# A change to a kernel

A Trainium2 kernel in Tile for eight cores. Each change is traced through the code before it is run; then its result is given, and at the end why.

## The inputs

From the reference program:

~~~python
kernel_name = 'mk_adj_ffn_d1_adj_r2_4bbfc5'
~~~

The reference program's inputs, by name, type and shape, before any split over the cores:

~~~text
x: bfloat16 [10000, 128]
adj: bfloat16 [10000, 10000]
L0_gnn_item_feat: bfloat16 [10000, 128]
L0_gnn_W_item: bfloat16 [128, 128]
L0_gnn_b_item: bfloat16 [128]
L0_gnn_W_user: bfloat16 [128, 128]
L0_gnn_b_user: bfloat16 [128]
L0_ffn_gate_w: bfloat16 [128, 8]
L0_ffn_gate_b: bfloat16 [8]
L0_ffn_w1: bfloat16 [8, 128, 512]
L0_ffn_b1: bfloat16 [8, 512]
L0_ffn_w2: bfloat16 [8, 512, 128]
L0_ffn_b2: bfloat16 [8, 128]
~~~

## The kernel

This version passes the check below. Parts that the changes do not touch are left out, as marked.

~~~python
import numpy as np
from contextlib import ExitStack
import concourse.bass as bass
import concourse.tile as tile
from concourse import mybir, masks
BF = mybir.dt.bfloat16
F32 = mybir.dt.float32
U32 = mybir.dt.uint32
I32 = mybir.dt.int32
ALU = mybir.AluOpType
ACTF = mybir.ActivationFunctionType
AX = mybir.AxisListType
N = 10000
D = 128
E = 8
F = 512
NB = 39
QW = NB * 64
TW = N - 4 * QW
CAP = 1563
S = 10
SIZES = [128] * 8 + [113] * 2
PB = [(0, 13), (13, 13), (26, 13)]
CHUNKS = [[8], [9]]
SPARSE = [[0, 1, 2, 3], [4, 5, 6, 7]]
NBK = 11
def input_shard_spec():
    return {}
def kernel(tc, ins, outs):
    nc = tc.nc
# ... lines 31 to 40 left out
    with es:
# ... lines 42 to 48 left out
        psz = ent(tc.psum_pool(name="psz", bufs=2))
        pse = ent(tc.psum_pool(name="pse", bufs=2))
        psh = ent(tc.psum_pool(name="psh", bufs=2))
        psy_p = ent(tc.psum_pool(name="psy", bufs=2))
        def rowbase(pid, s):
            if s < 8:
                return pid * 256 + (s // 2) * 2048
            return pid * 226 + 8192
        MS = tc.manual_schedule()
        MS.__enter__()
        item_sb = const.tile([128, NB, 2, 130], BF, name="item_sb")
        RAW = {}
        def load_item(j):
            b0, nb = PB[j]
            st = rawp.tile([128, 13 * 256], BF, name="ist", tag="raw")
            stv = st[:].rearrange("p (b f) -> p b f", f=256)
            for a in range(4):
                src = item[a * QW + 64 * b0 : a * QW + 64 * (b0 + nb), :].rearrange("(b r t) d -> r b (t d)", r=32, t=2)
                nc.sync.dma_start(out=stv[32 * a : 32 * a + 32, :, :], in_=src)
            IST[j] = stv
        IST = {}
        def copy_item(j):
            b0, nb = PB[j]
            nc.vector.tensor_copy(item_sb[:, b0 : b0 + nb, :, 0:128], IST[j].rearrange("p b (t d) -> p b t d", t=2))
        def load_adj(s, j):
            b0, nb = PB[j]
            R = SIZES[s]
            raw = rawp.tile([128, 4, 832], BF, name="raw", tag="raw")
            base = rowbase(pid_s, s)
            if R < 128:
                nc.gpsimd.memset(raw[:, 3, :].bitcast(F32), 0.0)
            for a in range(4):
                c0 = a * QW + 64 * b0
                if R == 128:
                    nc.sync.dma_start(
                        out=raw[32 * a : 32 * a + 32, :, :],
                        in_=adj[bass.ds(base, 256), c0 : c0 + 64 * nb].rearrange("(g c k) f -> k c g f", g=4, k=2)[s % 2],
                    )
                else:
                    nc.sync.dma_start(
                        out=raw[32 * a : 32 * a + 32, 0:3, :],
                        in_=adj[bass.ds(base, 192), c0 : c0 + 64 * nb].rearrange("(g c k) f -> k c g f", g=3, k=2)[s % 2],
                    )
                    nc.sync.dma_start(
                        out=raw[32 * a : 32 * a + 17, 3, :],
                        in_=adj[bass.ds(base + 192, 34), c0 : c0 + 64 * nb].rearrange("(c k) f -> k c f", k=2)[s % 2],
                    )
            RAW[s, j] = raw
        TT = {}
        def transp(s, j, half):
            b0, nb = PB[j]
            if half == 0:
                TT[s, j] = tp.tile([128, nb, 128, 2], BF, name="T")
            T = TT[s, j]
            g0 = 2 * half
            Tf = T[:].rearrange("p b c t -> p (b c t)").bitcast(F32).rearrange("p (b g c) -> p g b c", g=4, c=32)
            nc.vector.transpose(
                Tf[:, g0 : g0 + 2], RAW[s, j][:, g0 : g0 + 2, :].bitcast(F32).rearrange("p g (b r) -> p g b r", r=32)
            )
        wu_raw = const.tile([128, 128], BF, name="wu_raw")
        nc.gpsimd.dma_start(out=wu_raw[:], in_=ins["L0_gnn_W_user"][:, :])
        xs = const.tile([128, S, D], BF, name="xs")
# ... lines 111 to 115 left out
        wi_raw = const.tile([128, 128], BF, name="wi_raw")
        nc.gpsimd.dma_start(out=wi_raw[:], in_=ins["L0_gnn_W_item"][:, :])
        bub = const.tile([128, 2, 128], BF, name="bub")
        nc.gpsimd.dma_start(out=bub[:, 0, :], in_=ins["L0_gnn_b_user"][None, :].to_broadcast([128, 128]))
        nc.gpsimd.dma_start(out=bub[:, 1, :], in_=ins["L0_gnn_b_item"][None, :].to_broadcast([128, 128]))
        nc.gpsimd.dma_start(
            out=xs[:113, 8:10, :], in_=x[bass.ds(pid_g * 226 + 8192, 226), :].rearrange("(p k) d -> p k d", k=2)
        )
        idf = const.tile([128, 128], F32, name="idf")
        masks.make_identity(nc, idf[:])
        idb = const.tile([128, 128], BF, name="idb")
        nc.vector.tensor_copy(idb[:], idf[:])
        nc.gpsimd.memset(item_sb[:, :, :, 128:129], 1.0)
        mhalf = const.tile([128, 1], F32, name="mhalf")
        nc.gpsimd.memset(mhalf[:], -0.5)
        item_tail = const.tile([TW, 130], BF, name="item_tail")
        nc.gpsimd.memset(item_tail[:, 128:129], 1.0)
        nc.gpsimd.dma_start(out=item_tail[:, 0:128], in_=item[4 * QW : N, :])
        atail = const.tile([128, S, TW], BF, name="atail")
# ... lines 135 to 142 left out
        zrow = const.tile([1, 512], BF, name="zrow")
        nc.gpsimd.memset(zrow[:], 0.0)
        iota8 = const.tile([128, 8], F32, name="iota8")
        nc.gpsimd.iota(iota8[:], pattern=[[1, 8]], base=0, channel_multiplier=0, allow_small_or_imprecise_dtypes=True)
        gw_r = const.tile([128, 8], BF, name="gw_r")
        gb_r = const.tile([128, 8], BF, name="gb_r")
        b1r = const.tile([8, 512], BF, name="b1r")
        b2r = const.tile([8, 128], BF, name="b2r")
        mask_lt = const.tile([8, 128], F32, name="mask_lt")
        ones_bb = const.tile([128, 128], BF, name="ones_bb")
        thr = const.tile([128, 4], F32, name="thr")
        iotab = const.tile([128, NBK], F32, name="iotab")
        lt8 = const.tile([128, 8, 8], F32, name="lt8")
        b2w = const.tile([1, 8, 128], BF, name="b2w")
        xl = const.tile([128, NBK, 128], BF, name="xl")
        zx = xl[:].rearrange("p b d -> p (b d)")
        Xs = nc.dram_tensor("xs_rows", [128 * NBK, 128], BF)
        Ys = nc.dram_tensor("ys_rows", [128 * NBK, 128], F32)
        gwf = const.tile([128, 8], F32, name="gwf")
        gbf = const.tile([128, 8], F32, name="gbf")
        triu = const.tile([128, 128], BF, name="triu")
        triu_s = const.tile([128, 128], BF, name="triu_s")
        ones_b = const.tile([128, 1], BF, name="ones_b")
        ones_b1 = const.tile([1, 128], BF, name="ones_b1")
        ones_f = const.tile([8, 128], F32, name="ones_f")
        def late_consts():
            nc.gpsimd.dma_start(out=gw_r[:], in_=ins["L0_ffn_gate_w"][:, :])
            nc.gpsimd.dma_start(out=gb_r[:], in_=ins["L0_ffn_gate_b"][None, :].to_broadcast([128, 8]))
            nc.gpsimd.dma_start(out=b1r[:], in_=ins["L0_ffn_b1"][:, :])
            nc.gpsimd.dma_start(out=b2r[:], in_=ins["L0_ffn_b2"][:, :])
            nc.gpsimd.dma_start(out=mask_lt[:], in_=lt_d[bass.ds(pid_g * 8, 8), :])
            nc.gpsimd.memset(triu[:], 1.0)
            nc.gpsimd.affine_select(triu[:], triu[:], pattern=[[1, 128]], compare_op=ALU.is_ge, fill=0.0, base=0, channel_multiplier=-1)
            nc.gpsimd.tensor_tensor(out=triu_s[:], in0=triu[:], in1=idb[:], op=ALU.subtract)
            nc.gpsimd.memset(ones_b[:], 1.0)
            nc.gpsimd.memset(ones_b1[:], 1.0)
            nc.gpsimd.memset(ones_f[:], 1.0)
            nc.gpsimd.memset(ones_bb[:], 1.0)
            nc.gpsimd.iota(thr[:], pattern=[[128, 4]], base=0, channel_multiplier=0, allow_small_or_imprecise_dtypes=True)
            nc.gpsimd.iota(iotab[:], pattern=[[1, NBK]], base=0, channel_multiplier=0, allow_small_or_imprecise_dtypes=True)
            nc.gpsimd.memset(lt8[:], 1.0)
            nc.gpsimd.affine_select(lt8[:], lt8[:], pattern=[[1, 8], [-1, 8]], compare_op=ALU.is_gt, fill=0.0, base=0, channel_multiplier=0)
            nc.gpsimd.dma_start(out=b2w[:], in_=ins["L0_ffn_b2"][None, :, :])
            nc.gpsimd.memset(zx.bitcast(F32), 0.0)
            nc.gpsimd.dma_start(out=Xs[:, :].rearrange("(p b) d -> p (b d)", p=128), in_=zx)
            nc.gpsimd.tensor_copy(gwf[:], gw_r[:])
            nc.gpsimd.tensor_copy(gbf[:], gb_r[:])
        wiT = const.tile([128, 128], F32, name="wiT")
        wuT = const.tile([128, 128], F32, name="wuT")
        bif = const.tile([128, 128], F32, name="bif")
        userB = const.tile([128, S, D], F32, name="userB")
        yv = const.tile([128, S, D], F32, name="yv")
        atT = const.tile([TW, S, 128], BF, name="atT")
        def wprep(raw_w, dst):
            pt = pse.tile([128, 128], BF, name="pt", tag="pse")
            nc.tensor.transpose(pt[:], raw_w[:], idb[:])
            nc.scalar.copy(dst[:], pt[:])
        xnp = const.tile([128, 8, D], BF, name="xnp")
        rs0 = const.tile([128, S], F32, name="rs0")
        mv0 = const.tile([128, S, 2], F32, name="mv0")
        def user_ln(a, b):
            for s in range(a, b):
                st = work.tile([128, 6], F32, name="st")
                nc.vector.bn_stats(st[:], xs[:, s, :])
                nc.vector.bn_aggr(mv0[:, s, :], st[:])
            n = b - a
            nc.gpsimd.tensor_scalar_add(rs0[:, a:b], mv0[:, a:b, 1], 1e-5)
            nc.gpsimd.tensor_tensor(out=rs0[:, a:b], in0=rs0[:, a:b], in1=mhalf[:].to_broadcast([128, n]), op=ALU.pow)
        def user_xn(a, b):
            for s in range(a, b):
                nc.vector.tensor_scalar(yv[:, s, :], xs[:, s, :], mv0[:, s, 0:1], rs0[:, s : s + 1], op0=ALU.subtract, op1=ALU.mult)
        def user_t(a, b):
            n = b - a
            pt = psh.tile([128, 512], F32, name="ptx", tag="psh")
            for s in range(a, b):
                nc.tensor.transpose(pt[:, 128 * (s - a) : 128 * (s - a) + 128], yv[:, s, :], idf[:])
            xuT = hp.tile([128, 512], F32, name="xuT", tag="h")
            nc.scalar.copy(xuT[:, : 128 * n], pt[:, : 128 * n])
            return xuT
        def user_mm(a, b, xuT):
            n = b - a
            pu = psh.tile([128, 512], F32, name="pu", tag="psh")
            for s in range(a, b):
                k = 128 * (s - a)
                nc.tensor.matmul(pu[:, k : k + 128], lhsT=xuT[:, k : k + 128], rhs=wuT[:], start=True, stop=True)
            nc.vector.tensor_tensor(
                out=userB[:, a:b, :],
                in0=pu[:, : 128 * n].rearrange("p (s d) -> p s d", d=128),
                in1=bub[:, 0:1, :].to_broadcast([128, n, 128]),
                op=ALU.add,
            )
        def tails(a, b):
            ptb = pse.tile([TW, 5, 128], BF, name="ptb", tag="pse")
            for s in range(a, b):
                nc.tensor.transpose(ptb[:, s - a, : SIZES[s]], atail[: SIZES[s], s, :], idb[: SIZES[s], : SIZES[s]])
            if b == S:
                nc.scalar.copy(atT[:, a:8, :], ptb[:, : 8 - a, :])
                nc.scalar.copy(atT[:, 8:S, :113], ptb[:, 8 - a : S - a, :113])
            else:
                nc.scalar.copy(atT[:, a:b, :], ptb[:])
        x1 = const.tile([128, S, D], F32, name="x1")
        prb = const.tile([128, S], F32, name="prb")
        oh = const.tile([128, S, 8], BF, name="oh")
        ohf = const.tile([128, S, 8], F32, name="ohf")
        nc.gpsimd.memset(oh[:, 8:10, :], 0.0)
        nc.gpsimd.memset(ohf[:, 8:10, :], 0.0)
        nc.gpsimd.memset(prb[:, 8:10], 1.0)
        nc.gpsimd.memset(x1[:, 8:10, :], 0.0)
        w1 = const.tile([128, E, F], BF, name="w1")
        w2 = const.tile([128, E, 4, D], BF, name="w2")
        b1T = const.tile([128, 8, 4], F32, name="b1T")
        corr_h = const.tile([8, 128], BF, name="corr_h")
        corr_l = const.tile([8, 128], BF, name="corr_l")
        def load_w():
            for h in range(2):
                nc.sync.dma_start(out=w1[:, 4 * h : 4 * h + 4, :], in_=ins["L0_ffn_w1"][4 * h : 4 * h + 4].rearrange("e d f -> d e f"))
            for h in range(2):
                nc.sync.dma_start(
                    out=w2[:, 4 * h : 4 * h + 4], in_=ins["L0_ffn_w2"][4 * h : 4 * h + 4].rearrange("e (p c) d -> p e (c d)", c=4)
                )
        def prep_ffn():
            pt = pse.tile([128, 4, 8], BF, name="ptb1", tag="pse")
            for c in range(4):
                nc.tensor.transpose(pt[:, c, :], b1r[:].rearrange("e (p c) -> e c p", c=4)[:, c, :], idb[:8, :8])
            nc.vector.tensor_copy(b1T[:].rearrange("p e c -> p c e"), pt[:])
            b2f = const.tile([8, 128], F32, name="b2f")
            nc.vector.tensor_copy(b2f[:], b2r[:])
            h0 = const.tile([128, 32], BF, name="h0")
            nc.scalar.activation(h0[:], b1T[:].rearrange("p e c -> p (e c)"), ACTF.Relu)
            hc = const.tile([128, 8, 4, 8], BF, name="hc")
            for e in range(8):
                nc.gpsimd.tensor_scalar_mul(hc[:, e], h0[:, 4 * e : 4 * e + 4][:, :, None].to_broadcast([128, 4, 8]), -1.0)
                nc.gpsimd.memset(hc[:, e, :, e : e + 1], 0.0)
            pc = pse.tile([8, 128], F32, name="pc", tag="pse")
            for ec in range(32):
                nc.tensor.matmul(pc[:], lhsT=hc[:, ec // 4, ec % 4, :], rhs=w2[:, ec // 4, ec % 4, :], start=(ec == 0), stop=(ec == 31))
            corr = const.tile([8, 128], F32, name="corr")
            nc.vector.tensor_tensor(out=corr[:], in0=pc[:], in1=b2f[:], op=ALU.add)
            nc.vector.tensor_copy(corr_h[:], corr[:])
            nc.vector.tensor_tensor(out=corr_l[:], in0=corr[:], in1=corr_h[:], op=ALU.subtract)
        XM = {}
        OT = {}
        CI = {s: (i, c.index(s)) for i, c in enumerate(CHUNKS) for s in c}
        Z = {}
        def main(s):
            R = SIZES[s]
            z = psz.tile([128, 512], F32, name="z")
            Z[s] = z
            k = 0
            for j, (b0, nb) in enumerate(PB):
                T = TT.pop((s, j))
                for b in range(nb):
                    for t in range(2):
                        nc.tensor.matmul(
                            z[:R, 0:129], lhsT=T[:, b, :R, t], rhs=item_sb[:, b0 + b, t, 0:129], start=(j == 0 and b == 0 and t == 0), stop=False
                        )
                    k += 1
                    if k % 3 == 0 and k < 39:
                        yield
            nc.tensor.matmul(z[:R, 0:129], lhsT=atT[:, s, :R], rhs=item_tail[:, 0:129], start=False, stop=True)
        def fin_gen(ph, q0, nq):
            while guard_q:
                yield
            yield from finish(ph, q0, nq)
        def queue_ffn(s):
            ci, gi = CI[s]
            if s == CHUNKS[ci][-1]:
                ffn_q.append(ffn(ci))
            if s == 9:
                ffn_q.append(fin_gen("c", 4, 1))
                cnt_q.append(counts("c", 4, 1))
        held = [0]
        cnt_q = []
        def epilogue(s):
            R = SIZES[s]
            z = Z.pop(s)
            zs = work.tile([128, 129], F32, name="zs")
            nc.scalar.copy(zs[:R, :], z[:R, 0:129])
            yield
            pz = pse.tile([128, 256], F32, name="pz", tag="pse")
            held[0] += 1
            nc.tensor.transpose(pz[:, 0:R], zs[:R, 0:128], idf[:R, :R])
            tmp = work.tile([128, 128], F32, name="tmp")
            nc.scalar.activation(tmp[:R], bif[:R], ACTF.Identity, bias=0.0, scale=zs[:R, 128:129])
            yield
            zT = work.tile([128, 128], F32, name="zT")
            nc.scalar.copy(zT[:, :R], pz[:, 0:R])
            held[0] -= 1
            nc.gpsimd.tensor_tensor(out=tmp[:R], in0=tmp[:R], in1=userB[:R, s, :], op=ALU.add)
            yield
            pre = pse.tile([128, 256], F32, name="pre", tag="pse")
            held[0] += 1
            nc.tensor.matmul(pre[:R, 0:128], lhsT=zT[:, :R], rhs=wiT[:], start=True, stop=True)
            yield
            v = work.tile([128, 128], F32, name="v")
            nc.vector.tensor_tensor(out=v[:R], in0=pre[:R, 0:128], in1=tmp[:R], op=ALU.add)
            held[0] -= 1
            nc.vector.scalar_tensor_tensor(out=x1[:R, s, :], in0=v[:R], scalar=0.0, in1=xs[:R, s, :], op0=ALU.max, op1=ALU.add)
            st = work.tile([128, 6], F32, name="st1")
            nc.vector.bn_stats(st[:R], x1[:R, s, :])
            mv = work.tile([128, 2], F32, name="mv")
            nc.vector.bn_aggr(mv[:R], st[:R])
            yield
            yield
            rs = work.tile([128, 1], F32, name="rs")
            nc.gpsimd.tensor_scalar_add(rs[:R], mv[:R, 1:2], 1e-5)
            nc.gpsimd.tensor_tensor(out=rs[:R], in0=rs[:R], in1=mhalf[:R, 0:1], op=ALU.pow)
            yield
            yield
            xn = work.tile([128, D], F32, name="xn")
            nc.vector.tensor_scalar(xn[:R], x1[:R, s, :], mv[:R, 0:1], rs[:R, 0:1], op0=ALU.subtract, op1=ALU.mult)
            yield
            px = pse.tile([128, 256], F32, name="px", tag="pse")
            held[0] += 1
            nc.tensor.transpose(px[:, 0:R], xn[:R, :], idf[:R, :R])
            xnb = xnp[:, s, :] if s < 8 else work.tile([128, D], BF, name="xnb")
            nc.gpsimd.tensor_copy(xnb[:R], xn[:R])
            yield
            xnT = work.tile([128, 128], F32, name="xnT")
            nc.scalar.copy(xnT[:, :R], px[:, 0:R])
            held[0] -= 1
            yield
            pl = pse.tile([128, 256], F32, name="pl", tag="pse")
            held[0] += 1
            nc.tensor.matmul(pl[:R, 0:8], lhsT=xnT[:, :R], rhs=gwf[:], start=True, stop=True)
            yield
            lg = work.tile([128, 8], F32, name="lg")
            nc.vector.tensor_tensor(out=lg[:R], in0=pl[:R, 0:8], in1=gbf[:R], op=ALU.add)
            held[0] -= 1
            mx = work.tile([128, 8], F32, name="mx")
            nc.vector.max(out=mx[:R], in_=lg[:R])
            ix = work.tile([128, 8], U32, name="ix")
            nc.vector.max_index(out=ix[:R], in_max=mx[:R], in_values=lg[:R])
            ixf = work.tile([128, 1], F32, name="ixf")
            nc.vector.tensor_copy(ixf[:R], ix[:R, 0:1])
            nc.vector.tensor_scalar(oh[:R, s, :], iota8[:R], ixf[:R, 0:1], None, op0=ALU.is_equal)
            nm = work.tile([128, 1], F32, name="nm")
            nc.vector.tensor_scalar_mul(nm[:R], mx[:R, 0:1], -1.0)
            yield
            yield
            if s < 8:
                nc.scalar.activation(work.tile([128, 8], F32, name="ex")[:R], lg[:R], ACTF.Exp, bias=nm[:R, 0:1], scale=1.0, accum_out=prb[:R, s : s + 1])
                nc.gpsimd.tensor_copy(ohf[:R, s, :], oh[:R, s, :])
                for ci, gs in enumerate(SPARSE):
                    if gs[-1] == s:
                        sp_q.append(sparse(ci))
                        cnt_q.append(counts("ab"[ci], 2 * ci, 2))
                return
            Dm = work.tile([128, 8, 128], BF, name="Dm")
            for h in range(2):
                eng = nc.vector if (s == S - 1 and h == 1) else nc.gpsimd
                eng.tensor_tensor(
                    out=Dm[:R, 4 * h : 4 * h + 4, :R],
# ... lines 396 to 398 left out
                )
                yield
            yield
            ci, gi = CI[s]
            if gi == 0:
                XM[ci] = xmp.tile([128, 8, 128], BF, name="XM")
                OT[ci] = xmp.tile([8, 128], BF, name="OT")
            for hf in range(2):
                pm = psh.tile([128, 512], F32, name="pm", tag="psh")
                pmv = pm[:].rearrange("p (e t) -> p e t", e=4)
                nc.tensor.matmul(pmv[:, :, :R], lhsT=xnb[:R, :], rhs=Dm[:R, 4 * hf : 4 * hf + 4, :R], start=True, stop=True)
                nc.scalar.copy(XM[ci][:, 4 * hf : 4 * hf + 4, 128 * gi : 128 * gi + R], pmv[:, :, :R])
                yield
            po = pse.tile([8, 128], BF, name="po", tag="pse")
            held[0] += 1
            nc.tensor.transpose(po[:, :R], oh[:R, s, :], idb[:R, :R])
            yield
            nc.vector.tensor_copy(OT[ci][:, 128 * gi : 128 * gi + R], po[:, :R])
            held[0] -= 1
            queue_ffn(s)
            ex = work.tile([128, 8], F32, name="ex")
            nc.scalar.activation(ex[:R], lg[:R], ACTF.Exp, bias=nm[:R, 0:1], scale=1.0, accum_out=prb[:R, s : s + 1])
            yield
            nc.gpsimd.tensor_copy(ohf[:R, s, :], oh[:R, s, :])
        PY = {}
        ffn_q = []
        guard_q = []
        sp_q = []
        def sparse(ci):
            gs = SPARSE[ci]
            n, s0 = len(gs), gs[0]
            ohc = oh[:, s0 : s0 + n, :]
            while held[0] > 1:
                yield
            ps = pse.tile([128, 256], F32, name="ps", tag="pse")
# ... lines 434 to 436 left out
            nc.tensor.matmul(ppv, lhsT=triu[:], rhs=ohc, start=False, stop=False)
            for j in range(n):
                if j < n - 1:
                    nc.tensor.matmul(ppv[:, j + 1 :, :], lhsT=ones_bb[:], rhs=ohc[:, j : j + 1, :].to_broadcast([128, n - 1 - j, 8]), start=False, stop=False)
                nc.tensor.matmul(pct, lhsT=ones_bb[:], rhs=ohc[:, j, :], start=False, stop=(j == n - 1))
            pc = work.tile([128, 8 * n + 8], F32, name="pc_s")
            nc.vector.tensor_copy(pc[:], ps[:, 0 : 8 * n + 8])
            yield
            pr = pc[:, 0 : 8 * n].rearrange("p (s e) -> p s e", e=8)
            ct = pc[:, 8 * n : 8 * n + 8]
            V = nc.vector
            gt = work.tile([128, 8, n], F32, name="gt")
            V.tensor_tensor(out=gt[:], in0=ct[:, :, None].to_broadcast([128, 8, n]), in1=thr[:, None, :n].to_broadcast([128, 8, n]), op=ALU.is_gt)
            nb = work.tile([128, 8], F32, name="nb")
            V.tensor_reduce(out=nb[:], in_=gt[:], axis=AX.X, op=ALU.add)
            lm = work.tile([128, 8, 8], F32, name="lm")
            V.tensor_tensor(out=lm[:], in0=lt8[:], in1=nb[:, None, :].to_broadcast([128, 8, 8]), op=ALU.mult)
            bs = work.tile([128, 8], F32, name="bs")
            V.tensor_reduce(out=bs[:], in_=lm[:], axis=AX.X, op=ALU.add)
            yield
            w = work.tile([128, n, 8], F32, name="w_s")
            V.scalar_tensor_tensor(out=w[:], in0=pr, scalar=float(NBK), in1=bs[:, None, :].to_broadcast([128, n, 8]), op0=ALU.mult, op1=ALU.add)
            V.tensor_tensor(out=w[:], in0=w[:], in1=ohc, op=ALU.mult)
            m1 = work.tile([128, n], F32, name="m1")
            V.tensor_reduce(out=m1[:], in_=w[:], axis=AX.X, op=ALU.add)
            w2_ = work.tile([128, n, 8], F32, name="w_r")
            V.tensor_tensor(out=w2_[:], in0=pr, in1=ohc, op=ALU.mult)
            rk = work.tile([128, n], F32, name="rk")
            V.tensor_reduce(out=rk[:], in_=w2_[:], axis=AX.X, op=ALU.add)
            yield
            g2 = work.tile([128, n, n - 1], F32, name="g2")
            V.tensor_tensor(out=g2[:], in0=rk[:, :, None].to_broadcast([128, n, n - 1]), in1=thr[:, None, 1:n].to_broadcast([128, n, n - 1]), op=ALU.is_gt)
            kk = work.tile([128, n], F32, name="kk")
            V.tensor_reduce(out=kk[:], in_=g2[:], axis=AX.X, op=ALU.add)
            V.scalar_tensor_tensor(out=m1[:], in0=kk[:], scalar=-float(128 * NBK - 1), in1=m1[:], op0=ALU.mult, op1=ALU.add)
            ix = const.tile([128, n], I32, name=f"ix_s{ci}")
            V.tensor_scalar(ix[:], m1[:], -float(NBK), None, op0=ALU.add)
            en = work.tile([128, 8], F32, name="en")
            V.tensor_tensor(out=en[:], in0=bs[:], in1=nb[:], op=ALU.add)
            cm = work.tile([128, NBK, 8], F32, name="cm")
            V.tensor_tensor(out=cm[:], in0=iotab[:, :, None].to_broadcast([128, NBK, 8]), in1=en[:, None, :].to_broadcast([128, NBK, 8]), op=ALU.is_ge)
            ebf = work.tile([128, NBK], F32, name="ebf")
            V.tensor_reduce(out=ebf[:], in_=cm[:], axis=AX.X, op=ALU.add)
            eb = const.tile([128, NBK], I32, name=f"eb_s{ci}")
            V.tensor_scalar(eb[:], ebf[:], 7.0, None, op0=ALU.min)
            yield
            dm = []
            for j, s in enumerate(gs):
                d = nc.gpsimd.indirect_dma_start(
                    out=Xs[:, :], out_offset=bass.IndirectOffsetOnAxis(ap=ix[:, j : j + 1], axis=0), in_=xnp[:, s, :], in_offset=None
                )
                for o in dm:
                    tc.declare_no_dep(d.ins, o.ins, reason="rows of different tokens")
                dm.append(d)
            for _ in range(9):
                yield
            nc.sync.dma_start(out=xl[:].rearrange("p b d -> p (b d)"), in_=Xs[:, :].rearrange("(p b) d -> p (b d)", p=128))
            for _ in range(5):
                yield
            XT = const.tile([128, NBK, 128], BF, name="XT")
            for b0 in range(0, NBK, 8):
                k = min(8, NBK - b0)
                pt = psh.tile([128, 8, 128], BF, name="pt_s", tag="psh")
                for b in range(k):
                    nc.tensor.transpose(pt[:, b, :], xl[:, b0 + b, :], idb[:])
                nc.scalar.copy(XT[:, b0 : b0 + k, :], pt[:, :k, :])
                yield
            Yb = const.tile([128, NBK, 128], F32, name="Yb")
            pend = []
            pyb = [None]
            def second(b, h, v):
                if b % 4 == 0:
                    pyb[0] = psy_p.tile([128, 512], F32, name="py")
                    nc.tensor.matmul(pyb[0][:, :], lhsT=zrow[:, 0:128], rhs=zrow[:, :], start=True, stop=False)
                o = pyb[0][:, 128 * (b % 4) : 128 * (b % 4) + 128]
                for f in range(4):
                    nc.tensor.matmul(o, lhsT=h[:, f, :], rhs=w2[:, bass.ds(v, 1), f, :], start=False, stop=False)
                lastb = b % 4 == 3 or b == NBK - 1
                nc.tensor.matmul(o, lhsT=ones_b1[:], rhs=b2w[:, bass.ds(v, 1), :], start=False, stop=lastb)
                if lastb:
                    a = b - b % 4
                    nc.vector.tensor_copy(Yb[:, a : b + 1, :], pyb[0][:, : 128 * (b + 1 - a)].rearrange("p (b d) -> p b d", d=128))
            for b in range(NBK):
                v = nc.values_load(eb[0:1, b : b + 1], engines=[mybir.EngineType.PE, mybir.EngineType.Activation], min_val=0, max_val=7)
                ph = psh.tile([128, 4, 128], F32, name="ph", tag="psh")
                h = hp.tile([128, 4, 128], BF, name="h")
# ... lines 523 to 525 left out
                for f in range(4):
                    nc.scalar.activation(h[:, f, :], ph[:, f, :], ACTF.Relu, bias=b1T[:, bass.ds(v, 1), f], scale=1.0)
                pend.append((b, h, v))
                yield
                if len(pend) > 1:
# ... lines 531 to 544 left out
            yield from guard(gs, nc.gpsimd)
            while cnt_q:
                yield
            yield from finish("ab"[ci], 2 * ci, 2)
        def ffn(ci):
            gs = CHUNKS[ci]
            W = 128 * (len(gs) - 1) + SIZES[gs[-1]]
            py = psy_p.tile([128, 512], F32, name="py")
            nc.tensor.matmul(py[:, :256], lhsT=zrow[:, 0:128], rhs=zrow[:, :256], start=True, stop=False)
            PY[ci] = py
            pend = []
            def second(e, f, h):
                for i, s in enumerate(gs):
                    R = SIZES[s]
                    nc.tensor.matmul(py[:R, 128 * i : 128 * i + 128], lhsT=h[:, 128 * i : 128 * i + R], rhs=w2[:, e, f, :], start=False, stop=False)
            nf = 4 if len(gs) == 1 else 2
            for e in range(8):
                w1v = w1[:, e, :].rearrange("d (p c) -> d c p", c=4)
                for f0 in range(0, 4, nf):
                    ph = psh.tile([128, nf, 512 // nf], F32, name="ph", tag="psh")
                    h = hp.tile([128, nf, 512 // nf], BF, name="h")
                    for f in range(nf):
                        nc.tensor.matmul(ph[:, f, :W], lhsT=w1v[:, f0 + f, :], rhs=XM[ci][:, e, :W], start=True, stop=True)
                    for f in range(nf):
                        if f % 2:
                            nc.vector.tensor_scalar(h[:, f, :W], ph[:, f, :W], b1T[:, e, f0 + f : f0 + f + 1], 0.0, op0=ALU.add, op1=ALU.max)
                        else:
                            nc.scalar.activation(h[:, f, :W], ph[:, f, :W], ACTF.Relu, bias=b1T[:, e, f0 + f : f0 + f + 1], scale=1.0)
                        pend.append((e, f0 + f, h[:, f, :]))
                    while len(pend) > 4:
                        second(*pend.pop(0))
                    yield
# ... lines 577 to 579 left out
        def ffn_close(ci):
            gs = CHUNKS[ci]
            py = PY[ci]
            for i, s in enumerate(gs):
                R = SIZES[s]
                nc.tensor.matmul(py[:R, 128 * i : 128 * i + 128], lhsT=OT[ci][:, 128 * i : 128 * i + R], rhs=corr_h[:], start=False, stop=False)
                nc.tensor.matmul(py[:R, 128 * i : 128 * i + 128], lhsT=OT[ci][:, 128 * i : 128 * i + R], rhs=corr_l[:], start=False, stop=(i == len(gs) - 1))
            n = len(gs)
            W = n * D
            yc = yv[:, gs[0] : gs[0] + n, :]
            nc.vector.tensor_copy(yc, py[:, :W].rearrange("p (s d) -> p s d", d=D))
            guard_q.append(guard(gs, nc.gpsimd if ci == 0 else nc.vector))
        def guard(gs, ge):
            last = ge is nc.vector
            for s in gs:
                yi = yv[:, s, :]
                ng = work.tile([128, 128], F32, name="ng")
                rp = work.tile([128, 128], F32, name="rp")
                bad = work.tile([128, 128], U32, name="bad")
# ... lines 599 to 602 left out
                if not last:
                    yield
                ge.tensor_tensor(out=rp[:], in0=rp[:], in1=ng[:], op=ALU.add)
                nc.vector.tensor_scalar(bad[:], yi, 0.0, 0.0, op0=ALU.mult, op1=ALU.not_equal)
                if not last:
# ... lines 608 to 610 left out
        cum = const.tile([8, 6, 8], F32, name="cum")
        nc.vector.memset(cum[:, 0, :], 0.0)
        fins = {}
        ST = {}
        def counts(ph, q0, nq):
            s0, ns = 2 * q0, 2 * nq
            pcnt = pse.tile([1, 256], F32, name="pcnt", tag="pse")
            nc.tensor.matmul(pcnt[:, 0 : 8 * ns], lhsT=ones_b[:, 0:1], rhs=oh[:, s0 : s0 + ns, :].rearrange("p s e -> p (s e)"), start=True, stop=True)
            cnt2 = const.tile([1, nq, 2, 8], F32, name=f"cnt2_{ph}")
            nc.vector.tensor_copy(cnt2[:].rearrange("p q k e -> p (q k e)"), pcnt[:, 0 : 8 * ns])
            cnt = const.tile([1, nq * 8], F32, name=f"cnt_{ph}")
            nc.vector.tensor_tensor(out=cnt[:].rearrange("p (q e) -> p q e", e=8), in0=cnt2[:, :, 0, :], in1=cnt2[:, :, 1, :], op=ALU.add)
            call = const.tile([8, nq * 8], F32, name=f"call_{ph}")
            wgt = const.tile([128, ns], F32, name=f"wgt_{ph}")
# ... lines 625 to 632 left out
            for q in range(nq):
                nc.vector.tensor_tensor(out=cum[:, q0 + q + 1, :], in0=cum[:, q0 + q, :], in1=call[:, 8 * q : 8 * q + 8], op=ALU.add)
            yield
            while held[0] > 1:
                yield
            pp = pse.tile([128, 256], F32, name="pp", tag="pse")
# ... lines 639 to 648 left out
            pr = const.tile([128, ns, 8], F32, name=f"prr_{ph}")
            nc.vector.tensor_tensor(out=pr[:], in0=pp[:, 0 : 8 * ns].rearrange("p (s e) -> p s e", e=8), in1=ohf[:, s0 : s0 + ns, :], op=ALU.mult)
            pos = const.tile([128, ns], F32, name=f"pos_{ph}")
            nc.vector.tensor_reduce(out=pos[:], in_=pr[:], axis=AX.X, op=ALU.add)
            rp = const.tile([128, ns], F32, name=f"rprb_{ph}")
            nc.vector.reciprocal(rp[:], prb[:, s0 : s0 + ns])
            nc.vector.scalar_tensor_tensor(out=wgt[:], in0=pos[:], scalar=CAP + 0.5, in1=rp[:], op0=ALU.is_le, op1=ALU.mult)
        def finish(ph, q0, nq):
            s0, ns = 2 * q0, 2 * nq
            fin = const.tile([128, ns, D], BF, name=f"fin_{ph}")
            every = const.tile([128, 8, ns * D], BF, name="every_ab" if ph in "ab" else "every_c")
            wgt = ST[ph]
            for i in range(ns):
                nc.vector.scalar_tensor_tensor(out=fin[:, i, :], in0=yv[:, s0 + i, :], scalar=wgt[:, i : i + 1], in1=x1[:, s0 + i, :], op0=ALU.mult, op1=ALU.add)
                if nq > 1:
                    yield
            with tc.collective(replica_groups=[list(range(8))], shared_outs=[every[:]], sems=1) as cc:
                r1 = cc.sems[0]
                inc = cc.remote_dma_broadcast_einops(every[:], fin[:].rearrange("p s d -> p (s d)"), remote_sem=r1, repeat="R p f -> S p R f")
                cc.wait_inc(r1, inc, acquire=[every[:]])
            yield
            if nq > 1:
                for q in range(nq):
                    nc.sync.dma_start(
                        out=out[2048 * (q0 + q) : 2048 * (q0 + q + 1), :].rearrange("(r p k) d -> p r (k d)", r=8, k=2),
                        in_=every[:, :, 256 * q : 256 * q + 256],
                    )
            else:
                nc.sync.dma_start(out=out[8192:10000, :].rearrange("(r p k) d -> p r (k d)", r=8, k=2), in_=every[:113, :, :])
        epi_q = []
        user_q = []
        def step1(qq):
            while qq:
                try:
                    next(qq[0])
                    return True
                except StopIteration:
                    qq.pop(0)
            return False
        def step_all(qq):
            for g in list(qq):
                try:
                    next(g)
                except StopIteration:
                    qq.remove(g)
        load_item(0)
        load_adj(0, 0)
        load_item(1)
        load_adj(0, 1)
        load_item(2)
        load_adj(0, 2)
        load_w()
        user_ln(0, 8)
        late_consts()
        wprep(wu_raw, wuT)
        copy_item(0)
        transp(0, 0, 0)
        transp(0, 0, 1)
        XU = {}
        def ut(a, b):
            user_xn(a, b)
            XU[a] = user_t(a, b)
        def um(a, b):
            user_mm(a, b, XU[a])
        def wi_prep():
            wprep(wi_raw, wiT)
            nc.scalar.copy(bif[:], bub[:, 1, :])
        START = {
            0: [lambda: ut(0, 4), lambda: copy_item(1)],
            1: [lambda: um(0, 4)],
            2: [lambda: transp(0, 1, 0), lambda: ut(4, 8)],
            3: [lambda: transp(0, 1, 1)],
            4: [lambda: um(4, 8), lambda: copy_item(2)],
            5: [lambda: transp(0, 2, 0), lambda: tails(0, 5)],
            6: [lambda: transp(0, 2, 1), lambda: user_ln(8, 10)],
            8: [lambda: ut(8, 10), wi_prep],
            9: [lambda: um(8, 10)],
            10: [lambda: tails(5, 10)],
        }
        TQ = [(13 * s + 4 * j + 2 * h - 8, (s, j, h)) for s in range(1, S) for j in range(3) for h in range(2)]
        for s in range(S):
            if s + 1 < S:
                for j in range(3):
                    load_adj(s + 1, j)
            i = 0
            for _ in main(s):
                if s == 0:
                    for f in START.get(i, []):
                        f()
                while TQ and TQ[0][0] <= 13 * s + i:
                    transp(*TQ.pop(0)[1])
                step_all(epi_q)
                if held[0] < 2:
                    step1(user_q)
                if s == 1 and i == 8:
                    assert held[0] < 2
                    prep_ffn()
                step1(ffn_q)
                step1(guard_q)
                if held[0] < 2:
                    step1(cnt_q)
                step_all(sp_q)
                i += 1
            epi_q.append(epilogue(s))
        while epi_q or ffn_q or guard_q or cnt_q or sp_q:
            step_all(epi_q)
            step_all(sp_q)
            step1(ffn_q)
            step1(guard_q)
            if held[0] < 2:
                step1(cnt_q)
        MS.__exit__(None, None, None)
~~~

## The check

Each version is built for the chip and then run in the instruction-level simulator with its race detector on. The run must end, and the outputs must be finite and agree with the reference within bounds. A version can fail by a data race, a semaphore race, a deadlock, NaN or inf, wrong values, a read of memory that it has not written, or a refusal by the build. The simulator fills memory that was never written with NaN and refuses most reads of bytes that still belong to an earlier tile. Tile gives a tile its slot at its first write; tiles of one tag take their slots in the order in which the code first writes them, while other ready work may be reordered; a deadlock over slots is found when the kernel is built.

## Change 1, to the kernel above

~~~diff
--- before.py
+++ after.py
@@ -225,6 +225,9 @@
             for s in range(a, b):
                 k = 128 * (s - a)
                 nc.tensor.matmul(pu[:, k : k + 128], lhsT=xuT[:, k : k + 128], rhs=wuT[:], start=True, stop=True)
+            return pu
+        def user_add(a, b, pu):
+            n = b - a
             nc.vector.tensor_tensor(
                 out=userB[:, a:b, :],
                 in0=pu[:, : 128 * n].rearrange("p (s d) -> p s d", d=128),
@@ -253,9 +256,10 @@
         b1T = const.tile([128, 8, 4], F32, name="b1T")
         corr_h = const.tile([8, 128], BF, name="corr_h")
         corr_l = const.tile([8, 128], BF, name="corr_l")
-        def load_w():
+        def load_w1():
             for h in range(2):
                 nc.sync.dma_start(out=w1[:, 4 * h : 4 * h + 4, :], in_=ins["L0_ffn_w1"][4 * h : 4 * h + 4].rearrange("e d f -> d e f"))
+        def load_w2():
             for h in range(2):
                 nc.sync.dma_start(
                     out=w2[:, 4 * h : 4 * h + 4], in_=ins["L0_ffn_w2"][4 * h : 4 * h + 4].rearrange("e (p c) d -> p e (c d)", c=4)
@@ -264,20 +268,34 @@
             pt = pse.tile([128, 4, 8], BF, name="ptb1", tag="pse")
             for c in range(4):
                 nc.tensor.transpose(pt[:, c, :], b1r[:].rearrange("e (p c) -> e c p", c=4)[:, c, :], idb[:8, :8])
+            yield
+            yield
             nc.vector.tensor_copy(b1T[:].rearrange("p e c -> p c e"), pt[:])
+            yield
             b2f = const.tile([8, 128], F32, name="b2f")
             nc.vector.tensor_copy(b2f[:], b2r[:])
             h0 = const.tile([128, 32], BF, name="h0")
             nc.scalar.activation(h0[:], b1T[:].rearrange("p e c -> p (e c)"), ACTF.Relu)
+            yield
+            yield
             hc = const.tile([128, 8, 4, 8], BF, name="hc")
             for e in range(8):
                 nc.gpsimd.tensor_scalar_mul(hc[:, e], h0[:, 4 * e : 4 * e + 4][:, :, None].to_broadcast([128, 4, 8]), -1.0)
                 nc.gpsimd.memset(hc[:, e, :, e : e + 1], 0.0)
-            pc = pse.tile([8, 128], F32, name="pc", tag="pse")
+                if e % 2:
+                    yield
+            for _ in range(6):
+                yield
+            pcb = psy_p.tile([128, 512], F32, name="py")
+            pc = pcb[0:8, 0:128]
             for ec in range(32):
-                nc.tensor.matmul(pc[:], lhsT=hc[:, ec // 4, ec % 4, :], rhs=w2[:, ec // 4, ec % 4, :], start=(ec == 0), stop=(ec == 31))
+                if ec % 4 == 0:
+                    yield
+                nc.tensor.matmul(pc, lhsT=hc[:, ec // 4, ec % 4, :], rhs=w2[:, ec // 4, ec % 4, :], start=(ec == 0), stop=(ec == 31))
+            yield
+            yield
             corr = const.tile([8, 128], F32, name="corr")
-            nc.vector.tensor_tensor(out=corr[:], in0=pc[:], in1=b2f[:], op=ALU.add)
+            nc.vector.tensor_tensor(out=corr[:], in0=pc, in1=b2f[:], op=ALU.add)
             nc.vector.tensor_copy(corr_h[:], corr[:])
             nc.vector.tensor_tensor(out=corr_l[:], in0=corr[:], in1=corr_h[:], op=ALU.subtract)
         XM = {}
@@ -319,20 +337,28 @@
             zs = work.tile([128, 129], F32, name="zs")
             nc.scalar.copy(zs[:R, :], z[:R, 0:129])
             yield
+            yield
+            while held[0] > 1:
+                yield
             pz = pse.tile([128, 256], F32, name="pz", tag="pse")
             held[0] += 1
             nc.tensor.transpose(pz[:, 0:R], zs[:R, 0:128], idf[:R, :R])
             tmp = work.tile([128, 128], F32, name="tmp")
             nc.scalar.activation(tmp[:R], bif[:R], ACTF.Identity, bias=0.0, scale=zs[:R, 128:129])
             yield
+            yield
             zT = work.tile([128, 128], F32, name="zT")
             nc.scalar.copy(zT[:, :R], pz[:, 0:R])
             held[0] -= 1
             nc.gpsimd.tensor_tensor(out=tmp[:R], in0=tmp[:R], in1=userB[:R, s, :], op=ALU.add)
             yield
+            yield
+            while held[0] > 1:
+                yield
             pre = pse.tile([128, 256], F32, name="pre", tag="pse")
             held[0] += 1
             nc.tensor.matmul(pre[:R, 0:128], lhsT=zT[:, :R], rhs=wiT[:], start=True, stop=True)
+            yield
             yield
             v = work.tile([128, 128], F32, name="v")
             nc.vector.tensor_tensor(out=v[:R], in0=pre[:R, 0:128], in1=tmp[:R], op=ALU.add)
@@ -352,6 +378,9 @@
             xn = work.tile([128, D], F32, name="xn")
             nc.vector.tensor_scalar(xn[:R], x1[:R, s, :], mv[:R, 0:1], rs[:R, 0:1], op0=ALU.subtract, op1=ALU.mult)
             yield
+            yield
+            while held[0] > 1:
+                yield
             px = pse.tile([128, 256], F32, name="px", tag="pse")
             held[0] += 1
             nc.tensor.transpose(px[:, 0:R], xn[:R, :], idf[:R, :R])
@@ -362,9 +391,13 @@
             nc.scalar.copy(xnT[:, :R], px[:, 0:R])
             held[0] -= 1
             yield
+            yield
+            while held[0] > 1:
+                yield
             pl = pse.tile([128, 256], F32, name="pl", tag="pse")
             held[0] += 1
             nc.tensor.matmul(pl[:R, 0:8], lhsT=xnT[:, :R], rhs=gwf[:], start=True, stop=True)
+            yield
             yield
             lg = work.tile([128, 8], F32, name="lg")
             nc.vector.tensor_tensor(out=lg[:R], in0=pl[:R, 0:8], in1=gbf[:R], op=ALU.add)
@@ -409,6 +442,8 @@
                 nc.tensor.matmul(pmv[:, :, :R], lhsT=xnb[:R, :], rhs=Dm[:R, 4 * hf : 4 * hf + 4, :R], start=True, stop=True)
                 nc.scalar.copy(XM[ci][:, 4 * hf : 4 * hf + 4, 128 * gi : 128 * gi + R], pmv[:, :, :R])
                 yield
+            while held[0] > 1:
+                yield
             po = pse.tile([8, 128], BF, name="po", tag="pse")
             held[0] += 1
             nc.tensor.transpose(po[:, :R], oh[:R, s, :], idb[:R, :R])
@@ -447,36 +482,50 @@
             V = nc.vector
             gt = work.tile([128, 8, n], F32, name="gt")
             V.tensor_tensor(out=gt[:], in0=ct[:, :, None].to_broadcast([128, 8, n]), in1=thr[:, None, :n].to_broadcast([128, 8, n]), op=ALU.is_gt)
+            yield
             nb = work.tile([128, 8], F32, name="nb")
             V.tensor_reduce(out=nb[:], in_=gt[:], axis=AX.X, op=ALU.add)
+            yield
             lm = work.tile([128, 8, 8], F32, name="lm")
             V.tensor_tensor(out=lm[:], in0=lt8[:], in1=nb[:, None, :].to_broadcast([128, 8, 8]), op=ALU.mult)
+            yield
             bs = work.tile([128, 8], F32, name="bs")
             V.tensor_reduce(out=bs[:], in_=lm[:], axis=AX.X, op=ALU.add)
             yield
             w = work.tile([128, n, 8], F32, name="w_s")
             V.scalar_tensor_tensor(out=w[:], in0=pr, scalar=float(NBK), in1=bs[:, None, :].to_broadcast([128, n, 8]), op0=ALU.mult, op1=ALU.add)
+            yield
             V.tensor_tensor(out=w[:], in0=w[:], in1=ohc, op=ALU.mult)
+            yield
             m1 = work.tile([128, n], F32, name="m1")
             V.tensor_reduce(out=m1[:], in_=w[:], axis=AX.X, op=ALU.add)
+            yield
             w2_ = work.tile([128, n, 8], F32, name="w_r")
             V.tensor_tensor(out=w2_[:], in0=pr, in1=ohc, op=ALU.mult)
+            yield
             rk = work.tile([128, n], F32, name="rk")
             V.tensor_reduce(out=rk[:], in_=w2_[:], axis=AX.X, op=ALU.add)
             yield
             g2 = work.tile([128, n, n - 1], F32, name="g2")
             V.tensor_tensor(out=g2[:], in0=rk[:, :, None].to_broadcast([128, n, n - 1]), in1=thr[:, None, 1:n].to_broadcast([128, n, n - 1]), op=ALU.is_gt)
+            yield
             kk = work.tile([128, n], F32, name="kk")
             V.tensor_reduce(out=kk[:], in_=g2[:], axis=AX.X, op=ALU.add)
+            yield
             V.scalar_tensor_tensor(out=m1[:], in0=kk[:], scalar=-float(128 * NBK - 1), in1=m1[:], op0=ALU.mult, op1=ALU.add)
+            yield
             ix = const.tile([128, n], I32, name=f"ix_s{ci}")
             V.tensor_scalar(ix[:], m1[:], -float(NBK), None, op0=ALU.add)
+            yield
             en = work.tile([128, 8], F32, name="en")
             V.tensor_tensor(out=en[:], in0=bs[:], in1=nb[:], op=ALU.add)
+            yield
             cm = work.tile([128, NBK, 8], F32, name="cm")
             V.tensor_tensor(out=cm[:], in0=iotab[:, :, None].to_broadcast([128, NBK, 8]), in1=en[:, None, :].to_broadcast([128, NBK, 8]), op=ALU.is_ge)
+            yield
             ebf = work.tile([128, NBK], F32, name="ebf")
             V.tensor_reduce(out=ebf[:], in_=cm[:], axis=AX.X, op=ALU.add)
+            yield
             eb = const.tile([128, NBK], I32, name=f"eb_s{ci}")
             V.tensor_scalar(eb[:], ebf[:], 7.0, None, op0=ALU.min)
             yield
@@ -488,7 +537,7 @@
                 for o in dm:
                     tc.declare_no_dep(d.ins, o.ins, reason="rows of different tokens")
                 dm.append(d)
-            for _ in range(9):
+            for _ in range(12):
                 yield
             nc.sync.dma_start(out=xl[:].rearrange("p b d -> p (b d)"), in_=Xs[:, :].rearrange("(p b) d -> p (b d)", p=128))
             for _ in range(5):
@@ -676,7 +725,7 @@
             else:
                 nc.sync.dma_start(out=out[8192:10000, :].rearrange("(r p k) d -> p r (k d)", r=8, k=2), in_=every[:113, :, :])
         epi_q = []
-        user_q = []
+        misc_q = []
         def step1(qq):
             while qq:
                 try:
@@ -691,60 +740,71 @@
                     next(g)
                 except StopIteration:
                     qq.remove(g)
+        XU = {}
+        PU = {}
+        def ut(a, b):
+            XU[a] = user_t(a, b)
+        def um(a, b):
+            PU[a] = user_mm(a, b, XU[a])
+        def ua(a, b):
+            user_add(a, b, PU[a])
+        def wi_prep():
+            wprep(wi_raw, wiT)
+            nc.scalar.copy(bif[:], bub[:, 1, :])
         load_item(0)
         load_adj(0, 0)
         load_item(1)
         load_adj(0, 1)
         load_item(2)
         load_adj(0, 2)
-        load_w()
-        user_ln(0, 8)
-        late_consts()
+        copy_item(0)
+        user_ln(0, 4)
         wprep(wu_raw, wuT)
-        copy_item(0)
         transp(0, 0, 0)
         transp(0, 0, 1)
-        XU = {}
-        def ut(a, b):
-            user_xn(a, b)
-            XU[a] = user_t(a, b)
-        def um(a, b):
-            user_mm(a, b, XU[a])
-        def wi_prep():
-            wprep(wi_raw, wiT)
-            nc.scalar.copy(bif[:], bub[:, 1, :])
+        copy_item(1)
+        user_ln(4, 8)
+        late_consts()
         START = {
-            0: [lambda: ut(0, 4), lambda: copy_item(1)],
-            1: [lambda: um(0, 4)],
-            2: [lambda: transp(0, 1, 0), lambda: ut(4, 8)],
-            3: [lambda: transp(0, 1, 1)],
-            4: [lambda: um(4, 8), lambda: copy_item(2)],
-            5: [lambda: transp(0, 2, 0), lambda: tails(0, 5)],
-            6: [lambda: transp(0, 2, 1), lambda: user_ln(8, 10)],
-            8: [lambda: ut(8, 10), wi_prep],
-            9: [lambda: um(8, 10)],
-            10: [lambda: tails(5, 10)],
+            0: [lambda: transp(0, 1, 0)],
+            1: [lambda: transp(0, 1, 1), lambda: user_xn(0, 4)],
+            2: [lambda: copy_item(2)],
+            3: [lambda: user_xn(4, 8), lambda: user_ln(8, 10)],
+            4: [lambda: ut(0, 4)],
+            5: [lambda: tails(0, 5)],
+            6: [lambda: transp(0, 2, 0), lambda: um(0, 4)],
+            7: [lambda: transp(0, 2, 1), lambda: ut(4, 8)],
+            9: [lambda: ua(0, 4), lambda: um(4, 8)],
+            10: [lambda: user_xn(8, 10), wi_prep],
+            12: [lambda: ua(4, 8)],
+            14: [lambda: ut(8, 10)],
+            16: [lambda: um(8, 10)],
+            18: [lambda: ua(8, 10)],
+            20: [lambda: tails(5, 10)],
         }
-        TQ = [(13 * s + 4 * j + 2 * h - 8, (s, j, h)) for s in range(1, S) for j in range(3) for h in range(2)]
+        LA = 6
+        TQ = [(13 * s + 4 * j + 2 * h - LA, (s, j, h)) for s in range(1, S) for j in range(3) for h in range(2)]
         for s in range(S):
             if s + 1 < S:
                 for j in range(3):
                     load_adj(s + 1, j)
+            if s == 0:
+                load_w1()
+            if s == 1:
+                load_w2()
             i = 0
             for _ in main(s):
-                if s == 0:
-                    for f in START.get(i, []):
-                        f()
+                for f in START.get(13 * s + i, []):
+                    f()
                 while TQ and TQ[0][0] <= 13 * s + i:
                     transp(*TQ.pop(0)[1])
                 step_all(epi_q)
-                if held[0] < 2:
-                    step1(user_q)
-                if s == 1 and i == 8:
-                    assert held[0] < 2
-                    prep_ffn()
+                if s == 2 and i == 8:
+                    misc_q.append(prep_ffn())
                 step1(ffn_q)
                 step1(guard_q)
+                if held[0] < 2:
+                    step1(misc_q)
                 if held[0] < 2:
                     step1(cnt_q)
                 step_all(sp_q)
~~~

### Trace

1. The hunks, in order.
 - `user_mm` returns `pu` (tag `psh`), and a new `user_add` writes `userB[:, a:b, :]`.
 - `load_w` is split into `load_w1` and `load_w2`, both on the sync queue.
 - `prep_ffn` becomes a generator. Its `pt` stays in tag `pse`, and `pc` moves to a `py` tile of `psy_p`.
 - `epilogue` gains yields and `while held[0] > 1` guards before `pz`, `pre`, `px`, `pl` and `po`.
 - `sparse` gains yields between vector instructions, and its delay before the `xl` load becomes 12.
 - `user_q` becomes `misc_q`.
 - The prologue is reordered. `ut` no longer calls `user_xn`; `um` stores `PU[a]`; `ua` calls `user_add`.
 - `START` gets new keys and is looked up with `13 * s + i`. The transpose lead `LA` becomes 6, and `load_w2` is issued at s = 1.

2. How many trips does `for _ in main(s)` make? The counter `k` runs over 13 + 13 + 13 = 39 blocks, and the yield is under `if k % 3 == 0 and k < 39`. That gives k = 3, 6, ..., 36, which is 12 yields. So `i` takes 0 to 11. For s = 0 the key `13 * s + i` is 0..11; for s = 1 it is 13..24. The value 12 is skipped, as are 25, 38 and so on.

3. The keys of `START` are 0,1,2,3,4,5,6,7,9,10 (all reached in s = 0), then 12, then 14, 16, 18, 20 (s = 1, i = 1, 3, 5, 7). Key 12 holds `lambda: ua(4, 8)`. `START.get` is an exact match, unlike the `TQ` test, which uses `<=`. Does any other line call `ua(4, 8)` or `user_add`? The printed code has only `ua(0, 4)` at 9 and `ua(8, 10)` at 18. No later catch-up over `START` exists. The lambda is therefore never run.

4. What does the missing call leave unwritten? `user_add(4, 8, PU[4])` is the only writer of `userB[:, 4:8, :]`. The tile is made once with `const.tile([128, S, D], F32, name="userB")`, and no memset is printed for it. Its slices 0:4 and 8:10 are written, so it has an address. In `epilogue(4)`, the third piece of work executes `nc.gpsimd.tensor_tensor(out=tmp[:R], in0=tmp[:R], in1=userB[:R, s, :], op=ALU.add)` with s = 4. It runs in main(5) at i = 4 and reads 128 x 128 fp32 values nobody wrote. The same holds for s = 5, 6, 7. `epilogue` is partly left out, but this line and its operand are printed.

5. Could a build-time slot deadlock come earlier? Tag `psh`, 2 slots: `ptx` at 4 is drained by its copy. `pu`(0) is at 6 and `ptx`(4) at 7, so both slots are in use; `ptx` is drained at once. At 9 `ua(0, 4)` runs before `um(4, 8)`. `pu`(4) has no reader after its matmuls, so nothing later holds it. `ptx`(8) at 14, `pu`(8) at 16 and `ua` at 18 fit.

6. Tag `pse`, 2 slots: `prep_ffn` holds `pt` over two yields without raising `held`. Can two epilogue tiles come between? Counting from i = 0 of the next main, the epilogue takes `pz` at i = 2 and drops it at 4, takes `pre` at 6 and drops it at 8. In the following main it takes `px` at 2 and drops it at 3, then `pl` at 5 and drops it at 7. `pt` is taken at s = 2, i = 8 and read at i = 10. No epilogue takes a tile at 9 or 10, and `cnt_q` is empty until `epilogue(3)` ends. That window is clear. `tails(5, 10)` at s = 1, i = 7 meets only `pre` of `epilogue(0)`, so two slots suffice.

7. Tag `py`: the six yields after `hc`, with steps skipped while `held` is 2, put `pcb` at s = 4, i = 1, its first matmul at i = 3, and `corr` at s = 5, i = 1. `sparse(0)` is queued at s = 5, i = 9, so its `py` comes later. The start flag clears bits of one whole bank × quadrant, as the Trainium skill's PSUM page states. `pcb` has a bank to itself and one accumulation group, so interleaved matmuls elsewhere do no harm.

8. Is `w2` loaded before use? `load_w2` is issued at s = 1 and first read in main(4). `w1` is read in `sparse` and `ffn` after s = 5. `b1T` is written at s = 2, i = 10. These are data dependencies that Tile orders.

9. Do transposes precede their pops? T(s, 0) has keys 13s - 6 and 13s - 4, both before 13s - 2. T(s, 1) has 13s - 2 and 13s, needed after i = 3. T(s, 2) has 13s + 2 and 13s + 4, needed after i = 7. For s = 0, `transp(0, 2, 1)` at 7 precedes the third pop, which follows the i = 7 body. `copy_item(2)` at 2 is before it as well.

10. `yv` for 0:4 is written at 1 and read at 4; 4:8 at 3 and 7; 8:10 at 10 and 14. `bif` and `wiT` at 10 come before `epilogue(0)`. The `sparse` yields keep each value's writer ahead of its readers. The slot counts of `work`, `hp`, `tp` and `rawp`, and parts of `counts`, `ffn`, `guard` and `sparse`, are left out and carry no weight here.

11. Weighing. The skipped key 12 is certain on every schedule: `userB[:, 4:8, :]` is read without ever being written. The bytes are NaN-filled, but the cause is the unwritten read itself. No earlier deadlock or build refusal was found in the printed lines. The forecast is a failure at the `userB` read in `epilogue(4)`.

Verdict before the run: it reads memory that it has not written, or goes out of bounds (chance of passing: 3 in 100).

### Result

The version read memory that it had not written, or went out of bounds.

~~~text
concourse.bass_interp.WorkerFailure: Worker process crashed during simulation: 1 (exit code 1), 2 (exit code 1), 3 (exit code 1), 4 (exit code 1), 5 (exit code 1), 6 (exit code 1), 7 (exit code 1), 8 (exit code 1)
Worker 1 raised RuntimeError: Attempt to read data for sbuf tensor userB_186 (id: 39) accessed memory that's uninitialized
(The other workers' errors are in this exception's `raised`, and on stderr.)
~~~

## Trying a fix

Step 4 of the trace already names this fault, and step 3 its origin: key 12 of `START` matches no value of `13 * s + i`. The uninitialized read of `userB_186`, reported by worker 1, fits `userB[:, 4:8, :]`. The existing `ua(4, 8)` needs a key that is reached.

~~~diff
--- before.py
+++ after.py
@@ -777,5 +777,5 @@
             9: [lambda: ua(0, 4), lambda: um(4, 8)],
             10: [lambda: user_xn(8, 10), wi_prep],
-            12: [lambda: ua(4, 8)],
+            13: [lambda: ua(4, 8)],
             14: [lambda: ut(8, 10)],
             16: [lambda: um(8, 10)],
~~~

Key 13 is reached at s = 1, i = 0, so `userB[:, 4:8, :]` is written long before `epilogue(4)`. `pu` from `um(4, 8)` keeps its `psh` slot until then; `ptx` for 8:10 comes at 14 and can use the other slot. Every other `START` key is reached, and the failing version was already built. The remaining risk is a race or wrong values beyond the first read that stopped the simulator. Chance of passing: 90 in 100.

The patched version passed the check.

The pass confirms the cause: with `ua(4, 8)` at key 13, no further race, unwritten read or wrong value shows; the patched version was not run on a chip. The patch cures the fault by making the missing call. Key 13 is the first trip after key 11, so no trip of lead before `epilogue(4)` is given up. No other entry needs mending: the remaining `START` keys are all reached, and `TQ` tests with `<=`.

## Why change 1 failed

A tile's slice must be written before an instruction such as this `tensor_tensor` reads it; the check lists a read of memory that it has not written as a failure, and the simulator refuses it. Before the change, `user_mm` held the addition itself, and `um(4, 8)` stood at key 4, looked up by `i` alone within s = 0, where every key of the table was reached. A chip would be harmed too: the code would add whatever SBUF held into tiles 4 to 7 (not run).

The trace in hindsight. Step 3 decided it, resting on step 2's count, and step 4 followed it to the unwritten slice. Recounted: `pz` at i = 2, the `userB` read at i = 4, `pcb` at s = 4, i = 1, `corr` at s = 5, i = 1, and the `TQ` keys all agree. The failing version was built and its simulation began, which settles the doubt of steps 5 and 6 about a slot deadlock. The patched version passed with only the key moved, so nothing else in the change fails the check. The message does not name the reader, and the pass does not single it out either; the printed lines point to `epilogue(4)`. The deciding steps rest on printed lines.

To carry over. When start-up work is moved into a table looked up by an exact computed key, enumerate the keys the loops really produce, here 12 trips against a stride of 13, and check that every table entry, above all one that writes a tile, is among them.
